# A change to a kernel

A Trainium2 kernel in raw Bass. Each change is traced through the code before it is run; then its result is given, and at the end why.

## The inputs

From the reference program:

~~~python
kernel_name = 'mk_gnn_preln_d2_gnn_r8_7c408c'
~~~

The reference program's inputs, by name, type and shape:

~~~text
x: float32 [6250, 256]
src: int32 [200000]
dst: int32 [200000]
edge_attr_64: float32 [200000, 64]
edge_type_16: int32 [200000]
edge_weight1: float32 [200000, 1]
L0_gnn_Wq: float32 [256, 256]
L0_gnn_Wk: float32 [256, 256]
L0_gnn_Wv: float32 [256, 256]
L0_gnn_W1: float32 [64, 256]
L0_gnn_b1: float32 [256]
L0_gnn_W2: float32 [256, 8]
L0_gnn_b2: float32 [8]
L0_gnn_Wo: float32 [256, 256]
L0_gnn_bo: float32 [256]
L1_gnn_weight: float32 [16, 256, 256]
L1_gnn_gate_weight: float32 [16, 256, 1]
~~~

## The kernel

This version passes the check below. Parts that the changes do not touch are left out, as marked.

~~~python
from contextlib import ExitStack
import concourse.bass as bass
from concourse import mybir
F32 = mybir.dt.float32
BF16 = mybir.dt.bfloat16
I32 = mybir.dt.int32
ALU = mybir.AluOpType
ACT = mybir.ActivationFunctionType
AX = mybir.AxisListType
P = 128
N, E, D, H, FE, RELS = 6250, 200000, 256, 8, 64, 16
HD = D // H
HD1 = HD + 1
BLOCKS = -(-N // P)
NPAD = BLOCKS * P
LAST_ROWS = N - (BLOCKS - 1) * P
GE = 2 * P
GROUPS = 16 * BLOCKS
# ... lines 19 to 21 left out
U = 4
STEPS = GROUPS + BLOCKS - 1
ITERS = STEPS // U
CHUNKS = GROUPS // U
TSTEPS = STEPS + U
TCOLS = 2 * TSTEPS
GCOLS = 2 * GROUPS
# ... lines 29 to 31 left out
Q32 = P // U
R = 8
CH = STEPS // R
KV = D + H * HD1
PENS = 770
LINE = 44
LINES = 160
WIN = 16 * (2 + 1 + 2 + U)
assert STEPS % (2 * R) == 0 and GROUPS % U == 0 and GROUPS * GE >= E and PADNODE >= N
def wait(eng, sem, value):
    if isinstance(value, int) and value <= 0:
        return
    eng.wait_ge(sem, value)
def hold(eng, sem, value, passed):
    eng.wait_ge(sem, value)
    eng.sem_inc(passed, 1)
def build(nc, x, src, dst, edge_attr, edge_type, edge_weight, wq, wk, wv, w1, b1, w2, b2, wo, bo,
          rel_w, gate_w, out):
    kv_d = nc.dram_tensor("kv_d", [NPAD, KV], F32, kind="Internal").ap()
    dstrow_d = nc.dram_tensor("dstrow_d", [TSTEPS, 2 * P], BF16, kind="Internal").ap()
    pens_d = nc.dram_tensor("pens_d", [TSTEPS, PENS], BF16, kind="Internal").ap()
    line_d = nc.dram_tensor("line_d", [1, CH, LINES], F32, kind="Internal").ap()
    src_d = nc.dram_tensor("src_d", [P, TCOLS], I32, kind="Internal").ap()
    rel_d = nc.dram_tensor("rel_d", [P, GCOLS], I32, kind="Internal").ap()
    norm_d = nc.dram_tensor("norm_d", [P, GCOLS], F32, kind="Internal").ap()
    past_d = nc.dram_tensor("past_d", [1, GROUPS], I32, kind="Internal").ap()
    mlp_d = nc.dram_tensor("mlp_d", [GROUPS * H, GE], F32, kind="Internal").ap()
    msg_d = nc.dram_tensor("msg_d", [RELS * NPAD, D], F32, kind="Internal").ap()
    with ExitStack() as ctx:
        def sb(name, shape, dt=F32):
            return ctx.enter_context(nc.sbuf_tensor(name, shape, dt))
        t = {}
        t["dst"] = sb("t_dst", [P, TCOLS])
        t["steps"] = sb("t_steps", [P, TSTEPS], I32)
        t["block"] = t["steps"][0:1, :]
        t["groups"] = t["steps"][32:33, :]
        t["gbase"] = t["steps"][64:65, 0:CH]
# ... lines 69 to 83 stand in the diff
                message_sums(nc, t, x1, msg_d, rel_d, norm_d, past_d, out)
def phase(nc):
# ... lines 86 to 91 left out
    def sb(name, shape, dt=F32):
        return ctx.enter_context(nc.sbuf_tensor(name, shape, dt))
    def ps(name, shape, dt=F32):
        return ctx.enter_context(nc.psum_tensor(name, shape, dt))
    def sem(name, n=None):
        if n is None:
            sems.append(nc.alloc_semaphore(name))
            return sems[-1]
        return [sem(f"{name}{i}") for i in range(n)]
    return ctx, sb, ps, sem
B = 7
# ... lines 103 to 109 stand in the diff
    p["w"] = sb("w_qkv", [P, 2, 3 * D])
    p["xin"] = sb("xin", [P, B, D])
    p["stats"] = sb("stats", [P, B, 6])
    p["mv"] = sb("mv", [P, B, 2])
# ... lines 114 to 130 left out
def load_batch(sp, p, x, i):
    wait(sp, p["xn_ready"], B * i)
    last = isinstance(i, int) and i == BATCHES - 1
    full = B - 1 if last else B
    rows = x[bass.ds(i * (B * P), full * P), :].rearrange("(j p) d -> p j d", p=P)
# ... lines 136 to 139 left out
def edge_tables(nc, t, p, x, wq, wk, wv, src, dst, edge_type, edge_weight, dstrow_d, src_d, rel_d, norm_d, past_d):
    ctx, sb, ps, sem = phase(nc)
    dstrow, drow, pens, lines = p["dstrow"], p["drow"], p["pens"], p["lines"]
    J = -(-GROUPS // P)
    FULL_J = FULL_GROUPS // P
    REST = FULL_GROUPS - FULL_J * P
    PADROWS = GROUPS - FULL_J * P
    with ctx:
# ... lines 148 to 171 left out
        nbase = sb("nbase", [P, TSTEPS])
# ... lines 173 to 192 left out
        link = sem("link")
# ... lines 194 to 345 left out
        def _(dve):
# ... lines 347 to 354 left out
            nc.vector.tensor_copy(t["iota"][:, :], iota_i[:, 0:P])
# ... lines 356 to 359 left out
            for j in range(J):
                rows = P if j < FULL_J else PADROWS
# ... lines 362 to 390 left out
            for m, (f, to, half, k) in enumerate(jobs[0:4]):
# ... lines 392 to 394 left out
                nc.vector.tensor_tensor(view, turned[m][:, 0:HS], nbase[:, a:b], ALU.subtract).then_inc(dst_taken, 1)
            dve.wait_ge(typ_in, 16 * 3)
            dve.wait_ge(src_cast, 1)
            nc.vector.scalar_tensor_tensor(out=rel_f, in0=typ_i[:, :, :], scalar=float(NPAD), in1=src_f,
                                           op0=ALU.mult, op1=ALU.add).then_inc(rel_cast, 1)
            for half in range(2):
                a, b = half * HS, half * HS + HS
                nc.vector.tensor_copy(grpf[:, a:b], count[half][0:1, 0:HS])
                nc.vector.tensor_scalar(t["groups"][:, a:b], count[half][32:33, 0:HS], 1.0, None, ALU.add)
# ... lines 404 to 406 left out
                nc.vector.scalar_tensor_tensor(out=blkf[:, a:b], in0=count[half][0:1, 0:HS], scalar=-1.0, in1=iota_s[0:1, a:b],
                                               op0=ALU.mult, op1=ALU.add).then_inc(base_ready, 1)
            dve.wait_ge(base_ready, 2)
            nc.vector.tensor_copy(t["block"], blkf[:, :])
            done(nc.vector.memset(moved[:, 0:1], 0.0))
            done(nc.vector.tensor_tensor(moved[:, 1:TSTEPS], grpf[:, 1:TSTEPS], grpf[:, 0:TSTEPS - 1], ALU.subtract))
            dve.wait_ge(p["std_ready"], 1)
            nc.vector.reciprocal(p["rstd"][:, :, :], p["std"][:, :, :]).then_inc(p["rstd_ready"], 1)
            dve.wait_ge(p["rstd_ready"], 1)
            for j in range(B):
                nc.vector.tensor_scalar(p["xn"][:, j, :], p["xin"][:, j, :], p["mv"][:, j, 0:1], p["rstd"][:, j, :],
                                        ALU.subtract, ALU.mult).then_inc(p["xn_ready"], 1)
# ... lines 419 to 440 left out
def blocks_loop(eng, body, last=BLOCKS):
# ... lines 442 to 448 left out
def node_projections(nc, t, p, q, att, x, kv_d, pens_d, line_d):
    ctx, sb, ps, sem = p["phase"]
# ... lines 451 to 454 left out
    SLOT = [0, 1, 2, 0, 1, 2, 1]
    TURN = [j % 2 for j in range(B)]
    BACK, TURN_BACK = ([next(d for d in range(1, B + 1) if ring[(j - d) % B] == ring[j]) for j in range(B)]
                       for ring in (SLOT, TURN))
# ... lines 459 to 464 stand in the diff
        kv = [ps(f"kv{i}", [P, 512]) for i in range(3)]
        dve_go = sem("dve_go")
        ones_set = sem("ones_set")
        differs_ready = sem("differs_ready")
        pens_ready = sem("pens_ready")
# ... lines 470 to 475 stand in the diff
        def batches(eng, iteration):
            iteration(0, True)
            with eng.Fori(1, BATCHES - 1) as i:
                iteration(i, True)
            iteration(BATCHES - 1, False)
        @block.sync
        def _(sp):
            def stores(i):
                for j in range(B):
                    n = B * i + j
                    sp.wait_ge(kv_ready, n + 1)
                    sp.dma_start(kv_d[bass.ds(n * P, P), :], kvo[:, j, :]).then_inc(kv_stored[j], 16)
            def store_lines(a, b):
                for h in range(a, b):
                    on, back = (R + 1) * h, (R + 1) * H + R * h
                    sp.dma_start(line_d[:, :, on:on + R + 1], lines[:, :, 0:R + 1]).then_inc(p["stored"], 16)
# ... lines 492 to 496 left out
            sp.dma_start(pens_d[0:full * P, :].rearrange("(c p) e -> p c e", p=P), pens[:, 0:full, :]).then_inc(p["stored"], 16)
            sp.dma_start(pens_d[full * P:TSTEPS, :], pens[0:TSTEPS - full * P, full, :]).then_inc(p["stored"], 16)
            store_lines(0, H // 2)
            sp.dma_start(line_d[:, :, 136:136 + R], lines[:, :, 9:9 + R]).then_inc(p["stored"], 16)
# ... lines 501 to 506 left out
            sp.dma_start(line_d[:, :, 144:144 + 2 * R], lines[:, :, 27:27 + 2 * R]).then_inc(p["stored"], 16)
            stores(BATCHES - 2)
            stores(BATCHES - 1)
            for j in range(B):
                sp.wait_ge(kv_stored[j], 16 * BATCHES)
            sp.wait_ge(p["stored"], 16 * (2 + 2 + 2 * H + 2))
# ... lines 513 to 519 stand in the diff
                nc.vector.bn_stats(stats[:, j, :], xin[:, j, :]).then_inc(stats_ready, 1)
            def aggregate(i, js):
                hold(dve, stats_ready, B * i + js[-1] + 1, dve_go)
# ... lines 523 to 528 left out
            def normalise(i, j):
                nc.vector.tensor_scalar(xn[:, j, :], xin[:, j, :], mv[:, j, 0:1], rstd[:, j, :],
                                        ALU.subtract, ALU.mult).then_inc(xn_ready, 1)
            def loaded(i):
                if isinstance(i, int) and i == BATCHES - 1:
# ... lines 534 to 557 stand in the diff
                rows = min(P, TSTEPS - st * P)
                d = drow[0:rows, st, :]
                if st >= 2:
                    dve.wait_ge(pens_ready, st - 1)
                nc.vector.tensor_tensor(differs[0:rows, st % 2, 1:GE], d[:, 1:GE], d[:, 0:GE - 1], ALU.not_equal).then_inc(differs_ready, 1)
                nc.vector.tensor_scalar(pens[0:rows, st, 258:258 + GE], d, drow[0:rows, st, 0:1], -BIG, ALU.not_equal, ALU.mult)
                nc.vector.tensor_scalar(pens[0:rows, st, 514:514 + GE], d, drow[0:rows, st, GE - 1:GE], -BIG, ALU.not_equal, ALU.mult)
# ... lines 565 to 576 stand in the diff
                act.wait_ge(mv_ready, B * (i + 1))
                nc.scalar.activation(std[:, :, :], mv[:, :, 1:2], ACT.Sqrt, bias=t["eps"][:, 0:1]).then_inc(std_ready, 1)
            def take_turned(n, j):
                act.wait_ge(turned_ready, n + 1)
                wait(act, proj_ready, n + 1 - BACK[j])
                nc.scalar.activation(hT[:, SLOT[j], :, :], turned[TURN[j]][:, 0:2 * P].rearrange("p (c n) -> p c n", c=2),
                                     ACT.Relu).then_inc(hT_ready, 1)
            def iteration(i, more):
                for j in range(B):
                    n = B * i + j
# ... lines 587 to 597 stand in the diff
                    nc.scalar.activation(kvo[:, j, D:KV].rearrange("p (h c) -> p h c", h=H)[:, :, 0:HD], kv[s][:, D:2 * D].rearrange("p (h c) -> p h c", h=H),
                                         ACT.Copy).then_inc(kv_ready, 1)
# ... lines 600 to 603 left out
        def _(pe):
            def turn(n, j):
                pe.wait_ge(xn_ready, n + 1)
                wait(pe, hT_ready, n + 1 - TURN_BACK[j])
# ... lines 608 to 610 left out
            def iteration(i, more):
                for j in range(B):
                    n = B * i + j
                    s = SLOT[j]
# ... lines 615 to 620 stand in the diff
                    for c in range(2):
                        last = nc.tensor.matmul(kv[s][:, :], hT[:, s, c, :], w[:, c, D:3 * D], start=(c == 0), stop=(c == 1))
                    last.then_inc(proj_ready, 1)
# ... lines 624 to 627 left out
def block_of(nc, eng, t, s):
    return nc.values_load(t["block"][0:1, bass.ds(s, 1)], engines=(eng.engine,), min_val=0, max_val=BLOCKS - 1,
                          skip_runtime_bounds_check_because=IN_RANGE)
IN_RANGE = "counted on the chip: s - BLOCKS < group(s) <= s and below GROUPS, block(s) = s - group(s)"
def block_of(nc, eng, t, s):
# ... lines 633 to 640 stand in the diff
    ctx, sb, ps, sem = phase(nc)
    RH = R * H
    with ctx:
        w1s = sb("w1s", [P, D])
        w2s = sb("w2s", [P, 2, Q32])
        b1s = sb("b1s", [P, 2])
        b2s = sb("b2s", [P, 1])
        raw = sb("ef_raw", [P, U, P])
        efT = sb("efT", [P, U, P])
# ... lines 650 to 662 stand in the diff
        line = sb("line", [1, LINES - R])
        shift = sb("shift", [RH, R])
# ... lines 665 to 671 left out
        onward = sb("onward", [1, H, R])
        before = sb("before", [1, RH])
# ... lines 674 to 682 stand in the diff
        p_q = [ps(f"p_q{i}", [P, 512]) for i in range(2)]
        sums = [ps(f"sums{i}", [P, 512]) for i in range(2)]
        p_soft = ps("p_soft", [P, 512])
        p_score = p_soft[0:RH, 0:GE]
        p_back = p_soft[:, GE:GE + 2 * RH]
# ... lines 688 to 702 left out
        idx_in = sem("kv_idx_in", 2)
# ... lines 704 to 708 left out
        gathered = sem("kv_in", SLOTS)
# ... lines 710 to 714 left out
        prod_done = sem("prod_done")
        dots_done = sem("dots_done")
        score_done = sem("score_done")
        fwd_done = sem("fwd_done")
        top_done = sem("top_done")
        line_up = sem("line_up")
# ... lines 721 to 726 stand in the diff
        scale_ready = sem("scale_ready")
        wgt_ready = sem("wgt_ready")
        weighed = sem("weighed")
        summed = sem("summed")
        added = sem("added")
        scaled = sem("scaled")
        pool_go = sem("at_pool_go")
# ... lines 734 to 740 stand in the diff
        def passes(eng, body):
            body(0)
# ... lines 743 to 746 left out
        def is_step(s):
            return not isinstance(s, int) or 0 <= s < STEPS
        def is_chunk(c):
            return not isinstance(c, int) or 0 <= c < CH
# ... lines 751 to 847 left out
        def _(act):
# ... lines 849 to 851 left out
            def take_hidden(m, half):
                act.wait_ge(hid_done[half], m + 1)
                for k in range(2):
                    nc.scalar.activation(hid[:, k, :, :], p_hid[k][:, :].rearrange("p (g e) -> p g e", g=U), ACT.Relu,
                                         bias=b1s[:, half:half + 1]).then_inc(hid_ready[half], 1)
# ... lines 857 to 869 left out
            def pick(s, u):
# ... lines 871 to 873 left out
                nc.scalar.activation(pickT[:, u, :], far_node[:, :], ACT.Relu, scale=-1.0,
                                     bias=t["one"][:, 0:1]).then_inc(pick_ready, 1)
            def measure_dst(s):
                if not first(s):
                    act.wait_ge(hot_ready, s)
                for k in range(2):
                    nc.scalar.activation(far_dst[:, k, :], t["iota"][:, :], ACT.Abs, scale=-1.0,
                                         bias=t["dst"][:, bass.ds(2 * s + k, 1)]).then_inc(fard_ready, 1)
            def hot(s, x):
# ... lines 883 to 885 left out
                nc.scalar.activation(onehot[:, x, :, :], far_dst[:, :, :], ACT.Relu, scale=-1.0,
                                     bias=t["one"][:, 0:1]).then_inc(hot_ready, 1)
            def weights(c, x):
                act.wait_ge(drop_turned, c + 1)
                if not first(c):
# ... lines 891 to 899 stand in the diff
                    m = U * i + u // U
                    c = 2 * i + u // R - 1
                    if is_step(s + 3):
# ... lines 903 to 910 left out
                    if u % U == 3 and is_quad(m + 2):
                        take_ef(m + 2)
                    if is_step(s + 3):
# ... lines 914 to 919 stand in the diff
                measure(s, s, 0)
# ... lines 921 to 929 left out
        def _(pe):
            def turn_ef(m):
                pe.wait_ge(ef_in, 16 * (m + 1) if not (isinstance(m, int) and m == CHUNKS - 1) else 16 * (CHUNKS + 1))
# ... lines 933 to 942 left out
            def mlp_out(m, half):
# ... lines 944 to 954 stand in the diff
                b = block_of(nc, pe, t, s)
                pe.wait_ge(pick_ready, s + 1)
# ... lines 957 to 969 stand in the diff
                    nc.tensor.matmul(p_score[:, k::2], dots[:, x, k, :, :].rearrange("p r h -> p (r h)"), t["ident"][:, :],
                                     start=(k == 0), stop=False, skip_group_check=True)
                nc.tensor.matmul(p_score, place[:, :, :].rearrange("g r h -> g (r h)"), emlp[:, :], start=False, stop=True,
                                 skip_group_check=True).then_inc(score_done, 1)
            def up(c):
                hold(pe, top_done, c + 1, pe_go)
                nc.tensor.transpose(p_line[:, 0:RH], top[:, 0:1], t["ident"][0:RH, 0:RH])
# ... lines 977 to 982 stand in the diff
            def turn_drop(c):
                hold(pe, drop_done, c + 1, pe_go)
# ... lines 985 to 993 stand in the diff
                    last = nc.tensor.matmul(sums[u % 2][:, 0:KV - D], onehot[:, u % HOTS2, k, :], rows[:, u % SLOTS, k, D:KV],
                                            start=(k == 0), stop=(k == 1))
                last.then_inc(summed, 1)
            def body(i):
                for u in range(SLOTS):
# ... lines 999 to 1012 left out
                    if is_quad(m + 1):
# ... lines 1014 to 1018 left out
                        elif u % U == 2:
                            mlp_out(m + 1, 1)
# ... lines 1021 to 1027 stand in the diff
            hidden(0, 0)
            mlp_out(0, 0)
# ... lines 1030 to 1033 left out
        @block.vector
        def _(dve):
# ... lines 1036 to 1050 stand in the diff
                if not first(c):
                    hold(dve, drop_turned, c, dve_go)
# ... lines 1053 to 1060 stand in the diff
                    else:
                        dve.wait_ge(link, LINKS * c + n)
                flat = lambda x: x[:, :, :].rearrange("a h r -> a (h r)")
                by_head = lambda x: x.rearrange("a (r h) -> a h r", h=H)
                pen = lambda x, w: line[:, x:x + w].unsqueeze(1).to_broadcast([1, H, w])
                hold(dve, line_in, 16 * (c + 1), dve_go)
# ... lines 1067 to 1087 stand in the diff
                if not first(c):
                    dve.wait_ge(score_done, c)
                nc.vector.scalar_tensor_tensor(out=place[:, :, :], in0=shift[:, :].unsqueeze(2).to_broadcast([RH, R, H]),
                                               scalar=t["node"][0:RH, 0:1], in1=less_head[:, :, :], op0=ALU.subtract,
                                               op1=ALU.is_equal).then_inc(place_ready, 1)
            def drop(c):
                dve.wait_ge(line_down, c + 1)
                nc.vector.tensor_copy(ends[:, :], p_ends).then_inc(ends_link, 1)
                dve.wait_ge(ends_link, 3 * c + 1)
                nc.vector.scalar_tensor_tensor(out=top[:, :], in0=pens[:, 258:258 + GE], scalar=ends[:, 0:1], in1=top[:, :],
                                               op0=ALU.add, op1=ALU.max).then_inc(ends_link, 1)
                dve.wait_ge(ends_link, 3 * c + 2)
                nc.vector.scalar_tensor_tensor(out=top[:, :], in0=pens[:, 514:514 + GE], scalar=ends[:, 1:2], in1=top[:, :],
                                               op0=ALU.add, op1=ALU.max).then_inc(ends_link, 1)
# ... lines 1102 to 1117 stand in the diff
                dve.wait_ge(summed, s + 1)
                if u % R == 0:
# ... lines 1120 to 1127 stand in the diff
                    c = 2 * i + u // R - 1
                    if is_step(s):
                        dot(s, u, i, u // R)
                    if u % R == R - 1 and is_chunk(c + 1):
                        put(c + 1)
                    if is_chunk(c) and u % R < 3:
# ... lines 1134 to 1143 stand in the diff
                        v = u - LATE - 1
                        if v % R == 0:
                            rescale(s - LATE - 1, 2 * i + v // R)
                        add(s - LATE - 1, v % SLOTS, 2 * i + v // R)
            dve.wait_ge(cleared, 2 + H)
            passes(dve, body)
            dve.wait_ge(added, STEPS)
# ... lines 1151 to 1157 stand in the diff
assert STEPS % RING == 0 and GROUPS % RING == 0 and TSTEPS >= STEPS
def messages(nc, t, att, x1, x, wo, bo, rel_w, gate_w, msg_d):
    ctx, sb, ps, sem = phase(nc)
    QUARTERS = 4
    with ctx:
# ... lines 1163 to 1221 left out
        def _(sp):
# ... lines 1223 to 1249 left out
            for q in range(QUARTERS):
                sp.wait_ge(msg_stored[q], 16 * BLOCKS)
        @block.gpsimd
        def _(pool):
            pool.wait_ge(bo_in, 16)
            def add_bias(b, s, n):
                pool.wait_ge(x_in[s], 16 * (n + 1))
                nc.gpsimd.tensor_tensor(xin[:, s, :], xin[:, s, :], bos[:, :], ALU.add).then_inc(xb_ready[s], 1)
# ... lines 1258 to 1263 left out
        def next_of(b, s, n):
            return (b + 1, 1 - s, n if s == 0 else n + 1)
# ... lines 1266 to 1272 stand in the diff
                dve.wait_ge(den_link, 2 * b + 2)
                nc.vector.tensor_tensor(o[:, :, :], a[:, :, 0:HD], rden[:, :, :].to_broadcast([P, H, HD]), ALU.mult).then_inc(o_ready, 1)
            def residual(b, s, n):
                to = x1[:, bass.ds(b, 1), :].rearrange("p b d -> p (b d)")
                dve.wait_ge(wo_done, b + 1)
                dve.wait_ge(xb_ready[s], n + 1)
                nc.vector.tensor_tensor(to, p_o[:, 0:D], xin[:, s, :], ALU.add).then_inc(x1_ready, 1)
                hold(dve, x1_ready, b + 1, dve_go)
                nc.vector.bn_stats(stats[:, :], to).then_inc(ln_link, 1)
                hold(dve, ln_link, 3 * b + 1, dve_go)
                nc.vector.bn_aggr(mv[:, :], stats[:, :]).then_inc(ln_link, 1)
            def layer_norm(b, s, n):
                to = x1[:, bass.ds(b, 1), :].rearrange("p b d -> p (b d)")
# ... lines 1286 to 1311 left out
        def _(act):
# ... lines 1313 to 1324 left out
            def take(b, s, c):
# ... lines 1326 to 1328 left out
                for r in range(2):
                    last = nc.scalar.activation(msg[:, 2 * c + r, :], p_m[c % 4][:, r * D:(r + 1) * D], ACT.Copy,
                                                scale=gate[:, s, 2 * c + r:2 * c + r + 1])
# ... lines 1332 to 1408 left out
            all_blocks(pe, front_of([turn_o, project, turn_x, gates]), back)
def group_sums(nc, t, x1, msg_d, rel_d, norm_d, past_d, agg, out):
# ... lines 1411 to 1423 stand in the diff
        weighed = sem("m_weighed")
        summed = sem("m_summed")
        freed = sem("m_freed")
        added = sem("m_added")
# ... lines 1428 to 1430 left out
        pool_go = sem("m_pool_go")
# ... lines 1432 to 1436 left out
            body(count - 1)
        @block.gpsimd
# ... lines 1439 to 1452 stand in the diff
            def free(g):
                done = nc.values_load(past[:, bass.ds(g, 1)], engines=(sp.engine,), min_val=1, max_val=STEPS,
# ... lines 1455 to 1469 stand in the diff
            body(0)
            sp.wait_ge(past_in, 16)
# ... lines 1472 to 1477 left out
            sp.wait_ge(out_stored, 16 * BLOCKS)
        @block.scalar
        def _(act):
            def body(i):
                for u in range(RING):
                    g = RING * i + u
                    act.wait_ge(gathered[u], 32 * (i + 1))
                    for k in range(2):
                        last = nc.scalar.activation(rows[:, u, k, :], rows[:, u, k, :], ACT.Copy, scale=norm[:, bass.ds(2 * g + k, 1)])
                    last.then_inc(weighed, 1)
# ... lines 1488 to 1490 left out
        def _(pe):
            def body(i):
                for u in range(RING):
                    s = RING * i + u
                    groups = nc.values_load(t["groups"][:, bass.ds(s, 1)], engines=(pe.engine,), min_val=1, max_val=GROUPS,
                                            skip_runtime_bounds_check_because=IN_RANGE)
                    pe.wait_ge(onehot_ready, s + 1)
# ... lines 1498 to 1506 stand in the diff
        @block.vector
        def _(dve):
            def prepare(i, u):
# ... lines 1510 to 1512 left out
                nc.vector.tensor_tensor(onehot[:, u % HOTS, :, :], t["iota"][:, :].unsqueeze(1).to_broadcast([P, 2, P]),
                                        t["dst"][:, bass.ds(2 * s, 2)].unsqueeze(2).to_broadcast([P, 2, P]),
                                        ALU.is_equal).then_inc(onehot_ready, 1)
            def add(s, u):
                b = block_of(nc, dve, t, s)
                dve.wait_ge(summed, s + 1)
                if not (isinstance(s, int) and s == 0):
                    dve.wait_ge(added, s)
                to = agg[:, bass.ds(b, 1), :]
                nc.vector.tensor_tensor(to, to, sums[u % BANKS][:, 0:D].unsqueeze(1), ALU.add).then_inc(added, 1)
# ... lines 1523 to 1543 left out
def message_sums(nc, t, x1, msg_d, rel_d, norm_d, past_d, out):
    with nc.sbuf_tensor("agg", [P, BLOCKS, D], F32) as agg:
# ... lines 1546 to 1563 left out
~~~

## The check

Each version is built for the chip and then run in the instruction-level simulator with its race detector on. The run must end, and the outputs must be finite and agree with the reference within bounds. A version can fail by a data race, a semaphore race, a deadlock, NaN or inf, wrong values, a read of memory that it has not written, or a refusal by the build. The simulator fills memory that was never written with NaN and refuses most reads of bytes that still belong to an earlier tile.

## Change 1, to the kernel above

~~~diff
--- before.py
+++ after.py
@@ -69,15 +69,17 @@
         t["iota"] = sb("t_iota", [P, P])
         t["node"] = sb("t_node", [P, 1])
         t["ident"] = sb("t_ident", [P, P])
+        t["keep"] = sb("t_keep", [P, TSTEPS])
         t["eps"] = sb("t_eps", [P, 1])
         t["one"] = sb("t_one", [P, 1])
         p = projection_tiles(nc)
         edge_tables(nc, t, p, x, wq, wk, wv, src, dst, edge_type, edge_weight, dstrow_d, src_d, rel_d, norm_d, past_d)
         with ExitStack() as att_ctx:
-            att = att_ctx.enter_context(nc.sbuf_tensor("att", [P, BLOCKS, H, HD1], F32, side="right"))
-            with nc.sbuf_tensor("q", [P, BLOCKS, D], F32, side="right") as q:
-                node_projections(nc, t, p, q, att, x, kv_d, pens_d, line_d)
-                attend(nc, t, q, att, edge_attr, w1, b1, w2, b2, kv_d, mlp_d, dstrow_d, pens_d, line_d, src_d)
+            shelf = att_ctx.enter_context(nc.sbuf_tensor("shelf", [P, BLOCKS + 1, 3 * D], BF16, side="right"))
+            q = shelf[:, 1:BLOCKS + 1, :]
+            att = shelf[:, 0:BLOCKS, :].bitcast(F32)[:, :, 0:H * HD1]
+            node_projections(nc, t, p, q, att, x, kv_d, pens_d, line_d)
+            attend(nc, t, q, att, edge_attr, w1, b1, w2, b2, kv_d, mlp_d, dstrow_d, pens_d, line_d, src_d)
             with nc.sbuf_tensor("x1", [P, BLOCKS, D], F32) as x1:
                 messages(nc, t, att, x1, x, wo, bo, rel_w, gate_w, msg_d)
                 att_ctx.close()
@@ -103,7 +105,7 @@
 BATCHES = BLOCKS // B
 X_LOADS = 2
 ST = -(-TSTEPS // P)
-assert BATCHES * B == BLOCKS
+assert BATCHES * B == BLOCKS and ST == B
 def projection_tiles(nc):
     ctx, sb, ps, sem = phase(nc)
     p = {"phase": (ctx, sb, ps, sem)}
@@ -459,6 +461,7 @@
     with ctx:
         differs = sb("differs", [P, 2, GE])
         hT = sb("hT", [P, 3, 2, P])
+        qr = sb("qr", [P, B, D])
         kvo = sb("kvo", [P, B, KV])
         turned = [ps(f"xT{i}", [P, 512]) for i in range(2)]
         qq = [ps(f"qq{i}", [P, 512]) for i in range(3)]
@@ -470,6 +473,9 @@
         turned_ready = sem("xT_ready")
         hT_ready = sem("hT_ready")
         proj_ready = sem("proj_ready")
+        q0_ready = sem("q0_ready")
+        qr_ready = sem("qr_ready")
+        q1_ready = sem("q1_ready")
         kv_ready = sem("kv_ready")
         kv_stored = sem("kv_stored", B)
         block = ctx.enter_context(nc.Block())
@@ -513,7 +519,7 @@
         @block.gpsimd
         def _(pool):
             pool.memset(kvo[:, :, D:KV], 1.0).then_inc(ones_set, 1)
-            pool.memset(att[:, :, :, :], 0.0)
+            pool.memset(att[:, 0, :], 0.0)
         @block.vector
         def _(dve):
             def moments(i, j):
@@ -534,24 +540,45 @@
                     hold(dve, x_in, 16 * (X_LOADS * BATCHES + 1), dve_go)
                 else:
                     hold(dve, x_in, 16 * X_LOADS * (i + 1), dve_go)
+            def q_part(part, n):
+                return q[:, bass.ds(n, 1), part * D:(part + 1) * D].rearrange("p a d -> p (a d)")
+            def split(i, j):
+                n = B * i + j
+                first = isinstance(i, int) and i == 0
+                dve.wait_ge(q0_ready, n + 1)
+                nc.vector.scalar_tensor_tensor(out=qr[:, j, :], in0=qq[SLOT[j]][:, 0:D], scalar=HD ** -0.5, in1=q_part(0, n),
+                                               op0=ALU.mult, op1=ALU.subtract).then_inc(qr_ready, 1)
+                if not (first and j < 1):
+                    second(n - 1, (j - 1) % B)
+                if not (first and j < 2):
+                    third(n - 2, (j - 2) % B)
+            def second(n, j):
+                dve.wait_ge(qr_ready, n + 1)
+                nc.vector.tensor_copy(q_part(1, n), qr[:, j, :]).then_inc(q1_ready, 1)
+            def third(n, j):
+                dve.wait_ge(q1_ready, n + 1)
+                nc.vector.tensor_tensor(q_part(2, n), qr[:, j, :], q_part(1, n), ALU.subtract)
             def iteration(i, more):
                 for j in range(B):
+                    split(i, j)
+                    if isinstance(i, int) and i == 0:
+                        penalties(j)
                     if more:
-                        if j == 1:
+                        if j == 0:
                             loaded(i + 1)
                             for m in (0, 1, 2):
                                 moments(i + 1, m)
-                        elif j == 2:
+                        elif j == 1:
                             aggregate(i + 1, (0, 1, 2))
                             for m in (3, 4, 5, 6):
                                 moments(i + 1, m)
-                        elif j == 3:
+                        elif j == 2:
                             aggregate(i + 1, (3, 4, 5, 6))
-                        elif j == 5:
+                        elif j == 4:
                             invert(i + 1)
                             for m in (0, 1, 2):
                                 normalise(i + 1, m)
-                        elif j == 6:
+                        elif j == 5:
                             for m in (3, 4, 5, 6):
                                 normalise(i + 1, m)
             def penalties(st):
@@ -565,12 +592,14 @@
                 dve.wait_ge(differs_ready, st + 1)
                 nc.vector.tensor_scalar(pens[0:rows, st, 1:GE], differs[0:rows, st % 2, 1:GE], -BIG, None, ALU.mult).then_inc(pens_ready, 1)
             dve.wait_ge(p["pens_set"], 1)
-            for st in range(ST):
-                penalties(st)
             iteration(0, True)
             with dve.Fori(1, BATCHES - 2) as i:
                 iteration(i, True)
             iteration(BATCHES - 2, True)
+            iteration(BATCHES - 1, False)
+            second(BLOCKS - 1, B - 1)
+            third(BLOCKS - 2, B - 2)
+            third(BLOCKS - 1, B - 1)
         @block.scalar
         def _(act):
             def root(i):
@@ -587,11 +616,11 @@
                     s = SLOT[j]
                     if j < B - 1 or more:
                         take_turned(n + 1, (j + 1) % B)
-                    if j == 5 and more:
+                    if j == 3 and more:
                         root(i + 1)
                     act.wait_ge(proj_ready, n + 1)
-                    nc.scalar.activation(q[:, bass.ds(n, 1), :].rearrange("p a d -> p (a d)"), qq[s][:, 0:D], ACT.Copy,
-                                         scale=HD ** -0.5)
+                    nc.scalar.activation(q[:, bass.ds(n, 1), 0:D].rearrange("p a d -> p (a d)"), qq[s][:, 0:D], ACT.Copy,
+                                         scale=HD ** -0.5).then_inc(q0_ready, 1)
                     if not (isinstance(i, int) and i == 0):
                         act.wait_ge(kv_stored[j], 16 * i)
                     nc.scalar.activation(kvo[:, j, 0:D], kv[s][:, 0:D], ACT.Copy)
@@ -615,6 +644,7 @@
                     if j < B - 1 or more:
                         turn(n + 1, (j + 1) % B)
                     pe.wait_ge(hT_ready, n + 1)
+                    wait(pe, qr_ready, n + 1 - BACK[j])
                     wait(pe, kv_ready, n + 1 - BACK[j])
                     for c in range(2):
                         nc.tensor.matmul(qq[s][:, 0:D], hT[:, s, c, :], w[:, c, 0:D], start=(c == 0), stop=(c == 1))
@@ -633,8 +663,10 @@
     return nc.values_load(t["block"][:, bass.ds(s, 1)], engines=(eng.engine,), min_val=0, max_val=BLOCKS - 1,
                           skip_runtime_bounds_check_because=IN_RANGE)
 SLOTS = 2 * R
-LATE = R + 3
+LATE = R + 4
 PICKS = 4
+DOTS = 2
+WEIGHS = 2
 HOTS2 = 2
 PASSES = STEPS // SLOTS
 def attend(nc, t, q, att, edge_attr, w1, b1, w2, b2, kv_d, mlp_d, dstrow_d, pens_d, line_d, src_d):
@@ -650,13 +682,12 @@
         hid = sb("hid", [P, 2, U, P])
         mlp = sb("mlp", [P, P, 2])
         dsts = sb("dsts", [P, U, 2 * P], BF16)
-        far_node = sb("far_node", [P, 2 * P])
-        pickT = sb("pickT", [P, PICKS, 2 * P])
+        far_node = sb("far_node", [P, 2 * P], BF16)
+        pickT = sb("pickT", [P, PICKS, 2 * P], BF16)
         far_dst = sb("far_dst", [P, 2, P])
         onehot = sb("onehot", [P, HOTS2, 2, P])
         idx = sb("idx", [P, 2, 2 * R], I32)
         rows = sb("kv_rows", [P, SLOTS, 2, KV])
-        prod = sb("prod", [P, 2, D])
         dots = sb("dots", [P, 2, 2, R, H])
         emlp = sb("emlp", [RH, GE])
         pens = sb("pens", [RH, PENS], BF16)
@@ -674,9 +705,10 @@
         after = sb("after", [1, RH])
         newmax = sb("newmax", [1, H])
         fall = sb("fall", [1, H])
+        far_first = sb("far_first", [1, P])
         first_node = sb("first_node", [1, P])
         ends = sb("ends", [RH, 2])
-        wgt = sb("wgt", [P, 2, 2, R, H])
+        wgt = sb("wgt", [P, 2, R, 2, H])
         scale = sb("scale", [P, H])
         p_hid = [ps(f"p_hid{i}", [P, 512]) for i in range(2)]
         p_mlp = ps("p_mlp", [P, 512])
@@ -721,6 +753,8 @@
         link = sem("line_link")
         line_done = sem("line_done")
         line_down = sem("line_down")
+        far1_ready = sem("far_first_ready")
+        first_ready = sem("first_node_ready")
         ends_link = sem("ends_link")
         drop_done = sem("drop_done")
         drop_turned = sem("drop_turned")
@@ -734,7 +768,6 @@
         dve_go = sem("at_dve_go")
         pe_go = sem("at_pe_go")
         block = ctx.enter_context(nc.Block())
-        acc = att[:, :, :, :].rearrange("p b h c -> p b (h c)")
         chunks = edge_attr[0:FULL_GROUPS * GE, :].rearrange("(g p k) f -> p g (k f)", p=P, k=2)
         def first(i):
             return isinstance(i, int) and i == 0
@@ -891,9 +924,19 @@
                     act.wait_ge(scaled, c)
                 nc.scalar.activation(scale[:, :], p_scale, ACT.Exp).then_inc(scale_ready, 1)
                 if not (isinstance(c, int) and c < 2):
-                    act.wait_ge(weighed, R * (c - 1))
-                nc.scalar.activation(wgt[:, x, :, :, :].rearrange("p k r h -> p k (r h)"),
-                                     p_back.rearrange("p (k e) -> p k e", k=2), ACT.Exp).then_inc(wgt_ready, 1)
+                    act.wait_ge(weighed, R // WEIGHS * (c - 1))
+                nc.scalar.activation(wgt[:, x, :, :, :].rearrange("p r k h -> p k r h"),
+                                     p_back.rearrange("p (k r h) -> p k r h", k=2, h=H), ACT.Exp).then_inc(wgt_ready, 1)
+            def first_of(c):
+                if not first(c):
+                    act.wait_ge(first_ready, c)
+                nc.scalar.activation(far_first[:, :], t["iota"][0:1, :], ACT.Abs, scale=-1.0,
+                                     bias=t["dst"][0:1, bass.ds(2 * R * c, 1)]).then_inc(far1_ready, 1)
+                act.wait_ge(far1_ready, c + 1)
+                if not first(c):
+                    act.wait_ge(line_down, c)
+                nc.scalar.activation(first_node[:, :], far_first[:, :], ACT.Relu, scale=-1.0,
+                                     bias=t["one"][0:1, 0:1]).then_inc(first_ready, 1)
             def body(i):
                 for u in range(SLOTS):
                     s = SLOTS * i + u
@@ -914,6 +957,8 @@
                         pick(s + 3, (u + 3) % PICKS)
                     if is_step(s - LATE):
                         hot(s - LATE, (u - LATE) % HOTS2)
+                    if u % R == 0 and is_chunk(c):
+                        first_of(c)
                     if u % R == 3 and is_chunk(c):
                         weights(c, (u // R - 1) % 2)
             for s in range(3):
@@ -944,11 +989,9 @@
                 if half == 0 and not first(m):
                     pe.wait_ge(mlp_taken, m)
                 pe.wait_ge(hid_ready[half], 2 * m + 2)
-                for k in range(2):
-                    for g in range(U):
-                        last = nc.tensor.matmul(p_mlp[g * Q32:(g + 1) * Q32, k * P:(k + 1) * P], w2s[:, half, :],
-                                                hid[:, k, g, :], start=(half == 0 and k == 0), stop=(half == 1),
-                                                skip_group_check=True)
+                for g in range(U):
+                    last = nc.tensor.matmul(p_mlp[g * Q32:(g + 1) * Q32, 0:2 * P], w2s[:, half, :],
+                                            hid[:, :, g, :], start=(half == 0), stop=(half == 1), skip_group_check=True)
                 if half == 1:
                     last.then_inc(mlp_done, 1)
             def select(s, u):
@@ -957,13 +1000,15 @@
                 if not (isinstance(s, int) and s < 2):
                     pe.wait_ge(prod_done, s - 1)
                 for k in range(2):
-                    last = nc.tensor.matmul(p_q[u % 2][:, k * D:(k + 1) * D], pickT[:, u % PICKS, k * P:(k + 1) * P],
-                                            q[:, bass.ds(b, 1), :], start=True, stop=True)
+                    for part in range(3):
+                        last = nc.tensor.matmul(p_q[u % 2][:, k * D:(k + 1) * D], pickT[:, u % PICKS, k * P:(k + 1) * P],
+                                                q[:, bass.ds(b, 1), part * D:(part + 1) * D].rearrange("p b d -> p (b d)"),
+                                                start=(part == 0), stop=(part == 2))
                 last.then_inc(q_done, 1)
             def score(c, x):
                 pe.wait_ge(emlp_in, 16 * (c + 1))
                 hold(pe, place_ready, c + 1, pe_go)
-                hold(pe, dots_done, R * (c + 1), pe_go)
+                hold(pe, dots_done, R // DOTS * (c + 1), pe_go)
                 if not first(c):
                     hold(pe, wgt_ready, c, pe_go)
                 for k in range(2):
@@ -977,6 +1022,7 @@
                 nc.tensor.transpose(p_line[:, RH:2 * RH], top[:, GE - 1:GE], t["ident"][0:RH, 0:RH]).then_inc(line_up, 1)
             def down(c):
                 hold(pe, line_done, c + 1, pe_go)
+                hold(pe, first_ready, c + 1, pe_go)
                 nc.tensor.transpose(p_ends[:, 0:1], before[:, :], t["ident"][0:1, 0:1])
                 nc.tensor.transpose(p_ends[:, 1:2], after[:, :], t["ident"][0:1, 0:1])
                 nc.tensor.matmul(p_scale, first_node[:, :], fall[:, :], start=True, stop=True).then_inc(line_down, 1)
@@ -985,9 +1031,9 @@
                 for k in range(2):
                     last = nc.tensor.transpose(p_back[:, k * RH:(k + 1) * RH], fwd[:, k::2], t["ident"][0:RH, 0:RH])
                 last.then_inc(drop_turned, 1)
-            def add_up(s, u):
+            def add_up(s, u, batch):
                 pe.wait_ge(hot_ready, s + 1)
-                pe.wait_ge(weighed, s + 1)
+                pe.wait_ge(weighed, batch + 1)
                 if not (isinstance(s, int) and s < 2):
                     pe.wait_ge(added, s - 1)
                 for k in range(2):
@@ -1021,7 +1067,7 @@
                     if u % U == 2 and is_quad(m + 2):
                         turn_ef(m + 2)
                     if is_step(s - LATE - 1):
-                        add_up(s - LATE - 1, u - LATE - 1)
+                        add_up(s - LATE - 1, u - LATE - 1, SLOTS // WEIGHS * i + (u - LATE - 1) // WEIGHS)
             select(0, 0)
             pe.wait_ge(w_in, WIN)
             turn_ef(0)
@@ -1036,15 +1082,17 @@
             def dot(s, u, n, x):
                 dve.wait_ge(q_done, s + 1)
                 dve.wait_ge(gathered[u], 32 * (n + 1))
-                if not first(s):
-                    dve.wait_ge(dots_done, s)
-                nc.vector.tensor_tensor(prod[:, :, :], p_q[u % 2][:, :].rearrange("p (k d) -> p k d", k=2), rows[:, u, :, 0:D],
+                keys = rows[:, u, :, 0:D]
+                nc.vector.tensor_tensor(keys, p_q[u % 2][:, :].rearrange("p (k d) -> p k d", k=2), keys,
                                         ALU.mult).then_inc(prod_done, 1)
-                dve.wait_ge(prod_done, s + 1)
-                if u % R == 0 and not (isinstance(s, int) and s < 2 * R):
-                    dve.wait_ge(score_done, n * 2 + u // R - 1)
-                nc.vector.tensor_reduce(dots[:, x, :, u % R, :], prod[:, :, :].rearrange("p k (h c) -> p k h c", h=H),
-                                        AX.X, ALU.add).then_inc(dots_done, 1)
+                if (u + 1) % DOTS == 0:
+                    a, r = u + 1 - DOTS, (u + 1 - DOTS) % R
+                    dve.wait_ge(prod_done, s + 1)
+                    if r == 0 and not (isinstance(s, int) and s < 2 * R):
+                        dve.wait_ge(score_done, n * 2 + u // R - 1)
+                    nc.vector.tensor_reduce(dots[:, x, :, r:r + DOTS, :].rearrange("p k r h -> p r k h"),
+                                            rows[:, a:u + 1, :, 0:D].rearrange("p s k (h c) -> p s k h c", h=H),
+                                            AX.X, ALU.add).then_inc(dots_done, 1)
             def scans(c):
                 hold(dve, score_done, c + 1, dve_go)
                 hold(dve, pens_in, 16 * (c + 1), dve_go)
@@ -1053,8 +1101,8 @@
                 nc.vector.tensor_tensor_scan(fwd[:, :], pens[:, 0:GE], p_score, -BIG, ALU.add, ALU.max).then_inc(fwd_done, 1)
                 hold(dve, fwd_done, c + 1, dve_go)
                 nc.vector.tensor_tensor_scan(top[:, ::-1], pens[:, 1:GE + 1][:, ::-1], fwd[:, ::-1], -BIG, ALU.add, ALU.max).then_inc(top_done, 1)
-            LINKS = 9
-            def chain(c, s0):
+            LINKS = 8
+            def chain(c):
                 def linked(n, scan=False):
                     if scan:
                         hold(dve, link, LINKS * c + n, dve_go)
@@ -1067,21 +1115,19 @@
                 dve.wait_ge(line_up, c + 1)
                 nc.vector.tensor_copy(lastmax[:, :, 1:R + 1], by_head(p_line[:, RH:2 * RH])).then_inc(link, 1)
                 nc.vector.tensor_copy(firstmax[:, :, :], by_head(p_line[:, 0:RH])[:, :, ::-1]).then_inc(link, 1)
-                nc.vector.tensor_scalar(first_node[:, :], t["iota"][0:1, :], t["dst"][0:1, bass.ds(2 * s0, 1)], None,
-                                        ALU.is_equal).then_inc(link, 1)
                 linked(1, True)
                 nc.vector.tensor_tensor_scan(flat(carried), line[:, 0:H * (R + 1)], flat(lastmax), -BIG, ALU.add, ALU.max).then_inc(link, 1)
                 linked(2, True)
                 nc.vector.tensor_tensor_scan(flat(onward), line[:, H * (R + 1):H * (2 * R + 1)], flat(firstmax), -BIG, ALU.add, ALU.max).then_inc(link, 1)
-                linked(4)
+                linked(3)
                 nc.vector.tensor_tensor(by_head(before[:, :]), carried[:, :, 0:R], pen(136, R), ALU.add).then_inc(link, 1)
                 nc.vector.tensor_copy(lastmax[:, :, 0:1], carried[:, :, R:R + 1]).then_inc(link, 1)
-                linked(5)
+                linked(4)
                 nc.vector.tensor_tensor(by_head(after[:, :])[:, :, 0:R - 1], onward[:, :, R - 2::-1], pen(144, R - 1),
                                         ALU.add).then_inc(link, 1)
-                linked(6)
+                linked(5)
                 nc.vector.tensor_tensor(newmax[:, :], before[:, 0:H], onward[:, :, R - 1], ALU.max).then_inc(link, 1)
-                linked(9)
+                linked(8)
                 nc.vector.tensor_tensor(fall[:, :], before[:, 0:H], newmax[:, :], ALU.subtract).then_inc(line_done, 1)
             def put(c):
                 dve.wait_ge(shift_in, 16 * (c + 1))
@@ -1102,16 +1148,18 @@
                 dve.wait_ge(ends_link, 3 * c + 3)
                 nc.vector.tensor_tensor(fwd[:, :], p_score, top[:, :], ALU.subtract).then_inc(drop_done, 1)
             def weigh(s, u, c, x):
-                if u % R == 0:
+                r = u % R
+                if r == 0:
                     dve.wait_ge(wgt_ready, c + 1)
-                v = rows[:, u, :, D:KV].rearrange("p k (h c) -> p k h c", h=H)
-                nc.vector.tensor_tensor(v, v, wgt[:, x, :, u % R, :].unsqueeze(3).to_broadcast([P, 2, H, HD1]), ALU.mult).then_inc(weighed, 1)
+                v = rows[:, u:u + WEIGHS, :, D:KV].rearrange("p s k (h c) -> p (s k) h c", h=H)
+                w = wgt[:, x, r:r + WEIGHS, :, :].rearrange("p r k h -> p (r k) h").unsqueeze(3).to_broadcast([P, 2 * WEIGHS, H, HD1])
+                nc.vector.tensor_tensor(v, v, w, ALU.mult).then_inc(weighed, 1)
             def rescale(s, c):
                 b = block_of(nc, dve, t, s)
                 dve.wait_ge(scale_ready, c + 1)
                 if not first(s):
                     dve.wait_ge(added, s)
-                to = att[:, bass.ds(b, 1), :, :].rearrange("p b h c -> p (b h) c")
+                to = att[:, bass.ds(b, 1), :].rearrange("p b (h c) -> p (b h) c", h=H)
                 nc.vector.tensor_tensor(to, to, scale[:, :].unsqueeze(2).to_broadcast([P, H, HD1]), ALU.mult).then_inc(scaled, 1)
             def add(s, u, c):
                 b = block_of(nc, dve, t, s)
@@ -1120,8 +1168,9 @@
                     dve.wait_ge(scaled, c + 1)
                 if not first(s):
                     dve.wait_ge(added, s)
-                to = acc[:, bass.ds(b, 1), :]
-                nc.vector.tensor_tensor(to, to, sums[u % 2][:, 0:KV - D].unsqueeze(1), ALU.add).then_inc(added, 1)
+                to = att[:, bass.ds(b, 1), :].rearrange("p b e -> p (b e)")
+                nc.vector.scalar_tensor_tensor(out=to, in0=to, scalar=t["keep"][:, bass.ds(s, 1)], in1=sums[u % 2][:, 0:KV - D],
+                                               op0=ALU.mult, op1=ALU.add).then_inc(added, 1)
             def body(i):
                 for u in range(SLOTS):
                     s = SLOTS * i + u
@@ -1134,10 +1183,10 @@
                         if u % R == 0:
                             scans(c)
                         elif u % R == 1:
-                            chain(c, R * c)
+                            chain(c)
                         else:
                             drop(c)
-                    if is_step(s - LATE):
+                    if is_step(s - LATE) and (u - LATE) % WEIGHS == 0:
                         v = u - LATE
                         weigh(s - LATE, v % SLOTS, 2 * i + v // R, (v // R) % 2)
                     if is_step(s - LATE - 1):
@@ -1151,7 +1200,7 @@
 RING = 16
 TURNS = STEPS // RING
 GTURNS = GROUPS // RING
-PAIRS_IN_RING = RING // 2
+HALF = RING // 2
 BANKS = 8
 LAG = 6
 HOTS = 8
@@ -1266,7 +1315,7 @@
         @block.vector
         def _(dve):
             def normalise(b, s, n):
-                a = att[:, bass.ds(b, 1), :, :].rearrange("p b h c -> p (b h) c")
+                a = att[:, bass.ds(b, 1), :].rearrange("p b (h c) -> p (b h) c", h=H)
                 nc.vector.tensor_scalar(den[:, :, :], a[:, :, HD:HD1], 1.0e-30, None, ALU.max).then_inc(den_link, 1)
                 dve.wait_ge(den_link, 2 * b + 1)
                 nc.vector.reciprocal(rden[:, :, :], den[:, :, :]).then_inc(den_link, 1)
@@ -1411,13 +1460,13 @@
     ctx, sb, ps, sem = phase(nc)
     with ctx:
         onehot = sb("m_oh", [P, HOTS, 2, P])
-        idx = sb("m_idx", [P, PAIRS_IN_RING, 4], I32)
+        idx = sb("m_idx", [P, 2, 2 * HALF], I32)
         rows = sb("m_rows", [P, RING, 2, D])
         norm = sb("m_norm", [P, GCOLS])
         past = sb("m_past", [1, GROUPS], I32)
         sums = [ps(f"m_sums{i}", [P, 512]) for i in range(BANKS)]
         onehot_ready = sem("m_oh_ready")
-        idx_in = sem("m_idx_in", PAIRS_IN_RING)
+        idx_in = sem("m_idx_in", 2)
         norm_in = sem("m_norm_in")
         past_in = sem("m_past_in")
         gathered = sem("m_gathered", RING)
@@ -1439,14 +1488,14 @@
         def _(pool):
             def body(i):
                 for u in range(RING):
-                    if u % 2 == 0:
-                        hold(pool, idx_in[u // 2], 16 * (i + 1), pool_go)
-                    if not (isinstance(i, int) and i == 0):
-                        hold(pool, freed, RING * i + u + 1 - RING, pool_go)
+                    if u % HALF == 0:
+                        hold(pool, idx_in[u // HALF], 16 * (i + 1), pool_go)
+                    if u % 2 == 0 and not (isinstance(i, int) and i == 0):
+                        hold(pool, freed, HALF * i + u // 2 + 1 - HALF, pool_go)
                     for k in range(2):
-                        c = 2 * (u % 2) + k
+                        c = 2 * (u % HALF) + k
                         pool.indirect_dma_start(rows[:, u, k, :], None, msg_d[:, :],
-                                                bass.IndirectOffsetOnAxis(idx[:, u // 2, c:c + 1], 0)).then_inc(gathered[u], 16)
+                                                bass.IndirectOffsetOnAxis(idx[:, u // HALF, c:c + 1], 0)).then_inc(gathered[u], 16)
             turns(pool, body, GTURNS)
         @block.sync
         def _(sp):
@@ -1455,15 +1504,15 @@
                                       skip_runtime_bounds_check_because=IN_RANGE)
                 hold(sp, summed, done & 1023, freed)
             def body(i):
-                for v in range(PAIRS_IN_RING):
-                    g = RING * i + 2 * v
+                for v in range(2):
+                    g = RING * i + HALF * v
                     again = not (isinstance(i, int) and i == 0)
                     if again:
-                        sp.wait_ge(weighed, g + 2 - RING)
-                    sp.dma_start(idx[:, v, :], rel_d[:, bass.ds(2 * g, 4)]).then_inc(idx_in[v], 16)
+                        sp.wait_ge(weighed, g + HALF - RING)
+                    sp.dma_start(idx[:, v, :], rel_d[:, bass.ds(2 * g, 2 * HALF)]).then_inc(idx_in[v], 16)
                     if again:
-                        free(g - RING)
-                        free(g + 1 - RING)
+                        for last in range(1, HALF, 2):
+                            free(g + last - RING)
                     elif v == 0:
                         sp.dma_start(norm[:, :], norm_d).then_inc(norm_in, 16)
                         sp.dma_start(past[:, :], past_d).then_inc(past_in, 16)
@@ -1498,9 +1547,10 @@
                     pe.wait_ge(weighed, groups & 1023)
                     if not (isinstance(i, int) and i == 0 and u < BANKS):
                         pe.wait_ge(added, s + 1 - BANKS)
+                    slot = pe.snap((groups + RING - 1) & (RING - 1))
                     for k in range(2):
                         last = nc.tensor.matmul(sums[u % BANKS][:, 0:D], onehot[:, u % HOTS, k, :],
-                                                rows[:, bass.ds((groups + RING - 1) & (RING - 1), 1), k, :].rearrange("p a d -> p (a d)"),
+                                                rows[:, bass.ds(slot, 1), k, :].rearrange("p a d -> p (a d)"),
                                                 start=(k == 0), stop=(k == 1))
                     last.then_inc(summed, 1)
             turns(pe, body, TURNS)
~~~

### Trace

1. Hunks in order.
 - build: adds `t["keep"]` [P, TSTEPS] F32; `att` and `q` become views of one BF16 `shelf`.
 - assert: `ST == B`.
 - node_projections: new `qr` and semaphores `q0_ready`, `qr_ready`, `q1_ready`; `att[:, 0, :]` memset only.
 - vector: `split/second/third` write three BF16 parts of q; penalties and batch stages are moved.
 - scalar: q part 0 with an increment, root at j == 3. PE: a wait on `qr_ready`.
 - attend constants and tiles: LATE 12, DOTS, WEIGHS, BF16 `far_node`/`pickT`, no `prod`, `far_first`, `wgt` re-laid.
 - `first_of` on scalar replaces the DVE first-node link; LINKS 8.
 - `mlp_out` is widened, `select` has three parts, `add_up` counts batches, `dot` works in place, `weigh` is paired, `add` scales by `keep`.
 - messages: a view of att. group_sums: `idx` in halves, `freed` by pairs, `slot` by snap.

2. Sizes. BLOCKS = 49, GROUPS = 784, STEPS = 832, TSTEPS = 836, so ST = ceil(836/128) = 7 = B and the assert holds. `shelf` is 50*768*2 = 76,800 bytes against the former att 51,744 plus q 50,176; `keep` adds 3,344. In the attention phases the sum falls. In messages it rises by about 25 KB, and that phase's tiles are left out, so no total can be formed.

3. Do the shelf views collide? att block b lies in the first 528 BF16 columns of shelf row b; q block b is row b+1. So att block b covers part of q block b-1. In `add(s)`, block(s) = b means every step of block b-1 is earlier. The DVE passes `summed` at s+1; PE issues `select` for those earlier steps before that sum, and matmuls complete in program order by the Trainium skill's tensor engine page. The reuse is ordered.

4. What does the reuse require? att block 1 begins with BF16 q bits of block 0, and only `att[:, 0, :]` is cleared now. The old code cleared all of att. The new add is `in0=to, scalar=t["keep"][:, bass.ds(s, 1)], in1=sums..., op0=ALU.mult, op1=ALU.add`. So `keep` has to hold 0 on the first step of a block and 1 otherwise, in all 128 partitions.

5. Who writes `t["keep"]`? The name appears at its allocation in build and at the read in `add`. The hunk starts run 69→69, 103→105, 459→461: the offset stays +2 between them and no hunk falls in edge_tables (lines 140 to 440), so nothing there is changed. Lines left out existed before the change, when `t` had no such allocation, and they belong to both versions. `moved[:, 0:1]` gets 0 and `moved[:, 1:TSTEPS]` gets the differences of `grpf`, exactly the pattern `keep` would need, but no added line carries it into `t["keep"]`.

6. Could the bytes have been written under another name? `t_keep` is entered in the outer ExitStack with `t_ident` and `t_eps`, before any phase tile, and lives to the end. No earlier tile is shown in its place, and no view of it is taken. The first trip of `add` is s = 0, at i = 0, u = 13: it reads column 0 of `t_keep`, never written. The simulator holds NaN there, so att[0] becomes 0*NaN + sums = NaN. The operand itself is legal: a [P, 1] fp32 scalar in SBUF, one PSUM tensor input. This is a failure on every schedule.

7. Remaining places: the q split. At n = 0 `split` waits for `q0_ready` 1 and reads qq with part 0. At n = 1 it increments `qr_ready` and then runs `second(0, 0)`; at n = 2 `second(1)` and `third(0)`. The tail does `second(48)`, `third(47)`, `third(48)`, which completes the counts. Reuse of `qr[:, j, :]` comes seven steps later on the same engine, after `third` for the old n has been issued and after `second(n + 3)` has waited for `qr_ready` n + 4, an increment of a later instruction of that engine, which covers it. `wait(pe, qr_ready, n + 1 - BACK[j])` protects the qq slot.

8. Does chunk 0's order survive LATE 12? With c = 2i + u//R - 1, u = 8 is scans, 9 chain, 10 drop, scalar `weights` at 11, and `weigh(0)` at u = 12, `add_up(0)` at 13. `weigh` runs at even u - 12; at i = 1, u = 0, v = -12, slot 4, slice 4:6, c = 2 - 2 = 0. `add_up(0)` waits for `weighed` 1: batch = 8*0 + 0. At s = 3 batch is 1, which needs the second pair. `R // WEIGHS * (c - 1)` at c = 2 is 4, chunk 0's four pairs. These counts agree.

9. Link counts in `chain`: two copies, two scans, `before`, lastmax copy, `after`, `newmax` make 8 = LINKS; `linked(8)` sees all. `first_of(0)` needs no earlier value, and `down` holds `first_ready` 1 as well as `line_done` 1. `first_of(c)` waits `line_down` c before overwriting. Closed.

10. `dot`: keys are overwritten in place; at u = 1 the reduction waits `prod_done` s+1 = 2 and covers slots 0:2. `score` waits 4*(c+1), matching four reductions per chunk. `mlp_out` writes 256 columns per quadrant with `start` at half 0 only, each group on its own 32 partitions, so the zero regions stay separate.

11. group_sums: at i = 1, v = 0 sp does four frees for groups 1, 3, 5, 7; pool at u = 0 waits freed 8+0+1-8 = 1, at u = 2 for 2. `idx` half v is refilled after `weighed` 16 + 8 - 16 = 8, so its gathers have landed.

12. Weighing. The unwritten `t_keep` is met at the first `add` on any schedule, ahead of any output. It would surface as NaN through att into the result, but the cause and the first event is a read of never-written memory. The other traced places closed. The forecast is a failure by that read, with NaN as its visible form.

Verdict before the run: it reads memory that it has not written, or goes out of bounds (chance of passing: 4 in 100).

### Result

The version read memory that it had not written, or went out of bounds.

~~~text
RuntimeError: Attempt to read data for sbuf tensor t_keep (id: 11) accessed memory that's uninitialized
~~~

## Trying a fix

Steps 5 and 6 found it: `t_keep` (id 11) in the message is `t["keep"]`, read by `add` and never written. The repair must fill all 128 partitions; `nbase` likely holds each step's block base there, whereas `moved` likely occupies one partition.

~~~diff
--- before.py
+++ after.py
@@ -396,4 +396,6 @@
                 view = to[:, :].rearrange("p (s k) -> p k s", k=2)[:, k, a:b]
                 nc.vector.tensor_tensor(view, turned[m][:, 0:HS], nbase[:, a:b], ALU.subtract).then_inc(dst_taken, 1)
+            nc.vector.memset(t["keep"][:, 0:1], 0.0)
+            nc.vector.tensor_tensor(t["keep"][:, 1:TSTEPS], nbase[:, 1:TSTEPS], nbase[:, 0:TSTEPS - 1], ALU.is_equal)
             dve.wait_ge(typ_in, 16 * 3)
             dve.wait_ge(src_cast, 1)
~~~

Column 0 gets 0; every later column gets 1 exactly where the block base is unchanged. The subtracting loop has already read `nbase` on the same engine, so its waits should cover both halves, and the table is read two phases later, as `t["block"]` is. No count or space changes. The risks are the left-out filling of `nbase` and a second fault in the large change, which the early read hid. Chance of passing: 82 in 100.

The patched version passed the check.

The run bears out the guess about `nbase`, whose filling is in left-out lines: with the factor built from it, the outputs agree with the reference; that `moved` lies in one partition stays untested. The patch cures the fault and gives up nothing: no wait is added, and the shelf, the BF16 parts and the pairing remain. No hunk was tested alone, and the patched version was not run on a chip.

## Why change 1 failed

The rule is the simulator's: a vector instruction such as `add` may not read bytes that were never written, and allocating a tile writes nothing. The kernel before was safe because its plain `tensor_tensor` add onto a fully cleared `att` needed no such factor.

On a chip the values would be wrong too (not run): by the code the sums already in `att` would be scaled by leftover bytes. Even all zeros would discard earlier steps of a block.

The trace in hindsight. The forecast was right about the read. Steps 4 to 6 decided it: the needed 0/1 factor, the constant +2 hunk offset, and the read at s = 0.

Step 12 is false in "It would surface as NaN through att into the result" and "with NaN as its visible form", as is step 6 in "so att[0] becomes 0*NaN + sums = NaN": the run stopped with a RuntimeError at the read, before that product was formed.

Step 2 is false in "it rises by about 25 KB" for messages: that counts the shelf alone, and with `keep` the rise is 76,800 - 51,744 + 3,344 = 28,400 bytes. Step 1 is false in that the vector functions "write three BF16 parts of q": `split` writes `qr`, `second` and `third` write parts 1 and 2, and the scalar engine writes part 0.

Step 5 rested partly on left-out lines, by way of hunk offsets; the message confirms it. The patched version keeps the rest of the change, so the shelf overlap, paired counts and space that steps 2, 3 and 7 to 11 examined pass the check there.

To carry over. When a change reads a newly allocated tile, such as a per-step 0/1 factor in place of clearing an accumulator, find what writes its bytes, under that name or through a view, in every partition that is read and before the first read. A complete diff with no hunk in a left-out region shows that the region has not gained that line.
